# A change to a kernel

A Trainium2 kernel in raw Bass. Each change is traced through the code before it is run; then its result is given, and at the end why.

## The inputs

The reference program's inputs, by name, type and shape:

~~~text
dense_ctx: float32 [1024, 16]
ids: int32 [1024, 39]
tbl_0: float32 [12500, 16]
tbl_1: float32 [125000, 16]
tbl_2: float32 [1250, 16]
tbl_3: float32 [12500, 16]
tbl_4: float32 [12500, 16]
tbl_5: float32 [125000, 16]
tbl_6: float32 [12500, 16]
tbl_7: float32 [1250, 16]
tbl_8: float32 [1000, 16]
tbl_9: float32 [12500, 16]
tbl_10: float32 [125000, 16]
tbl_11: float32 [1250, 16]
tbl_12: float32 [12500, 16]
tbl_13: float32 [1250, 16]
tbl_14: float32 [125000, 16]
tbl_15: float32 [1000, 16]
tbl_16: float32 [12500, 16]
tbl_17: float32 [1250, 16]
tbl_18: float32 [1000, 16]
tbl_19: float32 [1000, 16]
tbl_20: float32 [1250, 16]
tbl_21: float32 [1000, 16]
tbl_22: float32 [1250, 16]
tbl_23: float32 [1000, 16]
tbl_24: float32 [125000, 16]
tbl_25: float32 [125000, 16]
tbl_26: float32 [1000, 16]
tbl_27: float32 [125000, 16]
tbl_28: float32 [125000, 16]
tbl_29: float32 [12500, 16]
tbl_30: float32 [1250, 16]
tbl_31: float32 [12500, 16]
tbl_32: float32 [1000, 16]
tbl_33: float32 [1000, 16]
tbl_34: float32 [12500, 16]
tbl_35: float32 [1250, 16]
tbl_36: float32 [125000, 16]
tbl_37: float32 [1250, 16]
tbl_38: float32 [1000, 16]
W_top1: float32 [272, 512]
b_top1: float32 [512]
W_top2: float32 [512, 256]
b_top2: float32 [256]
W_top3: float32 [256, 1]
L0_rec_W0: float32 [1521, 128]
L0_rec_W1: float32 [4992, 128]
~~~

## The kernel

This version passes the check below. Lines that stand in the diff are not repeated here, as marked.

~~~python
from contextlib import ExitStack
import numpy as np
# ... lines 3 to 8 stand in the diff
ALU = mybir.AluOpType
ACT = mybir.ActivationFunctionType
P = 128
BATCH = 1024
NF = 39
D = 16
NO = 128
ND = 16
H1, H2 = 512, 256
TILE = P
TILES = BATCH // TILE
STEP = 32
COLS = STEP * D
SPT = TILE // STEP
STEPS = BATCH // STEP
PAIR = 2 * TILE
PAIRS = BATCH // PAIR
SPP = PAIR // STEP
GROUPS = COLS // P
STRIPS = 2
OWNERS = 4
SHIFTS = NF // 2 + 1
ROWS = 3 * NF
# ... lines 32 to 39 stand in the diff
        m, j = row % NF, row // NF
        select[:, m, 0, row] = 1
        for c in range(CHUNKS):
            if row < KROWS[c]:
                select[:, (m + 3 * c + j) % NF, 1 + c, row] = 1
    stack = np.zeros((3, NF, NF), np.float32)
    stack[:, range(NF), range(NF)] = 1
    own = np.zeros((STRIPS, OWNERS, D, OWNERS), np.float32)
    own[:, range(OWNERS), :, range(OWNERS)] = 1
    return (select.reshape(ROWS, 1 + CHUNKS, ROWS), stack.reshape(ROWS, NF),
            own.reshape(P, OWNERS), np.eye(P, dtype=np.float32))
def build(nc, ids, tables, dense, w0a, w0b, w1, wt1, wt1d, wt2, wt3, b1, b2,
          select_d, stack_d, own_d, eye_d, out):
    with ExitStack() as ctx:
        def sb(name, shape, dt=F32):
            return ctx.enter_context(nc.sbuf_tensor(name, shape, dt))
        def bank(name, *shape):
            return ctx.enter_context(nc.psum_tensor(name, [P, *shape], F32))
        def sem(name):
            return ctx.enter_context(nc.semaphore(name))
        idx = sb("idx", [P, 2, NF], I32)
        select = sb("select", [P, 1 + CHUNKS, ROWS], BF16)
        stack = sb("stack", [P, NF], BF16)
        own = sb("own", [P, OWNERS])
        eye = sb("eye", [P, P])
        eye_bf = sb("eye_bf", [P, P], BF16)
        select_f = sb("select_f", [P, 1 + CHUNKS, ROWS])
# ... lines 67 to 74 stand in the diff
        wt3_sb = sb("wt3_sb", [P, H2 // P])
        b1_sb = sb("b1_sb", [P, H1 // P])
        b2_sb = sb("b2_sb", [P, H2 // P])
        dense_sb = sb("dense_sb", [P, PAIR])
        emb = sb("emb", [P, 2, NF, D])
        rest = sb("rest", [P, NF, D])
# ... lines 81 to 107 stand in the diff
        parts_ready = sem("parts_ready")
        parts_turned = sem("parts_turned")
        x3_ready = sem("x3_ready")
# ... lines 111 to 118 stand in the diff
        x1_turned = sem("x1_turned")
# ... lines 120 to 126 stand in the diff
        h2_done = sem("h2_done")
        h2_ready = sem("h2_ready")
        y_done = sem("y_done")
# ... lines 130 to 140 stand in the diff
            def load_idx(t, parity):
# ... lines 142 to 154 stand in the diff
            sp.dma_start(wt3_sb[:, :], wt3).then_inc(late_loaded, 16)
            sp.dma_start(b1_sb[:, :], b1).then_inc(late_loaded, 16)
            sp.dma_start(b2_sb[:, :], b2).then_inc(late_loaded, 16)
            def load_dense(k):
                sp.dma_start(dense_sb[0:ND, :], dense[:, bass.ds(k * PAIR, PAIR)]).then_inc(dense_loaded, 16)
            def store(k):
                sp.wait_ge(y_ready, k + 2)
                sp.dma_start(out[bass.ds(k * PAIR, PAIR), :].rearrange("b a -> a b"),
                             y[0:1, :]).then_inc(y_stored, 16)
            load_dense(0)
            with sp.Fori(0, PAIRS - 1) as k:
                for parity in range(2):
                    sp.wait_ge(gathered[parity], 16 * NF * (k + 1))
                    load_idx(2 * k + 2 + parity, parity)
                store(k)
                sp.wait_ge(y_stored, 16 * (k + 1))
                load_dense(k + 1)
            store(PAIRS - 1)
            sp.wait_ge(y_stored, 16 * PAIRS)
        @block.gpsimd
        def _(pool):
            def gather(k, parity):
                pool.wait_ge(idx_loaded[parity], 16 * k + 16)
                pool.nop(nofuse=True)
                for f in range(NF):
                    pool.indirect_dma_start(
                        emb[:, parity, f, :], None, tables[f],
                        bass.IndirectOffsetOnAxis(ap=idx[:, parity, f:f + 1].bitcast(U32), axis=0),
                    ).then_inc(gathered[parity], 16)
            gather(0, 0)
            gather(0, 1)
            with pool.Fori(1, PAIRS) as k:
                for parity in range(2):
                    pool.wait_ge(rest_ready, 2 * k + parity - 1)
                    gather(k, parity)
        @block.tensor
        def _(pe):
            def columns(j):
                u = j % SPP
                v = x3[0:ROWS, u // SPT, (u % SPT) * STEP:(u % SPT + 1) * STEP, :]
                return v.rearrange("p b d -> p (b d)")
            def turn_parts(t, half):
                if half == 0:
                    pe.wait_ge(parts_ready, t + 1)
                dst = work_ps[:, :].bitcast(BF16)
                for i in range(8):
                    last = nc.tensor.transpose(dst[0:ROWS, i * P:(i + 1) * P],
                                               parts[:, 8 * half + i, :, :].rearrange("p a m -> p (a m)"),
                                               eye_bf[:, :])
                last.then_inc(parts_turned, 1)
# ... lines 205 to 224 stand in the diff
                    last = nc.tensor.transpose(work_ps[:, g * P:(g + 1) * P],
                                               x1[:, j % 2, g * P:(g + 1) * P], eye[:, :])
                last.then_inc(x1_turned, 1)
            def turn_x(j):
                for g in range(GROUPS):
# ... lines 230 to 340 stand in the diff
                               work_ps[0:ROWS, :].bitcast(BF16).rearrange("p (d b) -> p d b", d=8)
                               ).then_inc(x3_ready, 1)
# ... lines 343 to 455 stand in the diff
            nc.vector.tensor_copy(select[0:ROWS, :, :], select_f[0:ROWS, :, :])
            for i in range(4):
# ... lines 458 to 478 stand in the diff
    nc = bacc.Bacc("TRN2", target_bir_lowering=False, num_devices=1)
    arrays = {}
    def given(name, a):
        name = "in_" + name
# ... lines 483 to 489 stand in the diff
    w0b = np.zeros((ROWS, CHUNKS, NO), np.float32)
    fields = np.arange(NF)
    for shift in range(SHIFTS):
        rows = slice((shift % 3) * NF, (shift % 3 + 1) * NF)
        w0a[rows, shift // 3] = w0[fields, (fields + shift) % NF]
        if shift:
            w0b[rows, shift // 3] = w0[(fields + shift) % NF, fields]
    wt1 = np.asarray(inputs["W_top1"])
    select, stack, own, eye = constants()
    args = [given("ids", ids), [given(f"tbl_{f}", inputs[f"tbl_{f}"]) for f in range(NF)],
            given("dense", np.asarray(inputs["dense_ctx"]).T),
            given("w0a", w0a), given("w0b", w0b), given("w1", inputs["L0_rec_W1"]),
            given("wt1", wt1[:2 * NO]), given("wt1d", wt1[2 * NO:]), given("wt2", inputs["W_top2"]),
            given("wt3", np.asarray(inputs["W_top3"]).reshape(H2 // P, P).T),
            given("b1", np.asarray(inputs["b_top1"]).reshape(H1 // P, P).T),
            given("b2", np.asarray(inputs["b_top2"]).reshape(H2 // P, P).T),
            given("select", select), given("stack", stack), given("own", own), given("eye", eye)]
    out = nc.dram_tensor("out_y", (BATCH, 1), F32, kind="ExternalOutput").ap()
    build(nc, *args, out)
    r = run_bass_kernel_spmd(nc, [arrays], core_ids=[0])
    return r.results[0]["out_y"]
~~~

## The check

Each version is built for the chip and then run in the instruction-level simulator with its race detector on. The run must end, and the outputs must be finite and agree with the reference within bounds. A version can fail by a data race, a semaphore race, a deadlock, NaN or inf, wrong values, a read of memory that it has not written, or a refusal by the build. The simulator fills memory that was never written with NaN and refuses most reads of bytes that still belong to an earlier tile.

## Change 1, to the kernel above

~~~diff
--- before.py
+++ after.py
@@ -3,6 +3,7 @@
 import concourse.bass as bass
 from concourse import mybir
 F32 = mybir.dt.float32
+F32R = mybir.dt.float32r
 BF16 = mybir.dt.bfloat16
 I32 = mybir.dt.int32
 U32 = mybir.dt.uint32
@@ -32,8 +33,14 @@
 CHUNKS = -(-SHIFTS // 3)
 KROWS = [min(SHIFTS - 3 * c, 3) * NF for c in range(CHUNKS)]
 NM = NF + 1
-ZBUFS = 4
+RING = 4
+AHEAD = 3
 LAG = 2
+SLICES = -(-NF // 2)
+ENTRIES = SPP * CHUNKS + SLICES
+HEAD = 4
+L2_STEP, L2_CHUNK = SPP + 1, 3
+assert ENTRIES % RING == 0 and SPP * CHUNKS % RING == 0 and HEAD >= LAG
 def constants():
     select = np.zeros((3, NF, 1 + CHUNKS, ROWS), np.float32)
     for row in range(ROWS):
@@ -67,8 +74,10 @@
         stack_f = sb("stack_f", [P, NF])
         ws_a = sb("ws_a", [P, CHUNKS, NO])
         ws_b = sb("ws_b", [P, CHUNKS, NO])
-        ws = sb("ws", [P, CHUNKS, NO])
-        w1_sb = sb("w1_sb", [P, NF, NO])
+        ws_h = sb("ws_h", [P, CHUNKS, NO], F32R)
+        ws_l = sb("ws_l", [P, CHUNKS, NO], F32R)
+        w1_h = sb("w1_h", [P, NF, NO], F32R)
+        w1_l = sb("w1_l", [P, NF, NO], F32R)
         wt1_sb = sb("wt1_sb", [P, 2, H1])
         wt1d_sb = sb("wt1d_sb", [P, H1])
         wt2_sb = sb("wt2_sb", [P, H1 // P, H2])
@@ -81,27 +90,33 @@
         parts = sb("parts", [P, D, 3, NF], BF16)
         x3 = sb("x3", [P, 2, TILE, D], BF16)
         first = sb("first", [P, 2, COLS])
-        z = sb("z", [P, ZBUFS, COLS])
+        ring_h = sb("ring_h", [P, RING, COLS], F32R)
+        ring_l = sb("ring_l", [P, RING, COLS], F32R)
         xb = sb("xb", [P, 4, GROUPS, OWNERS, NM])
         x1 = sb("x1", [P, 2, COLS])
         x1t = sb("x1t", [P, 2, GROUPS, NO])
         prod = sb("prod", [P, NM, PAIR])
+        out1 = sb("out1", [P, PAIR])
         out2 = sb("out2", [P, PAIR])
         h1 = sb("h1", [P, H1 // P, PAIR])
         h2 = sb("h2", [P, H2 // P, PAIR])
         y = sb("y", [1, PAIR])
-        second_ps = [bank(f"second_ps{i}", COLS) for i in range(2)]
+        w1_stage = prod[:, :, :].rearrange("p m b -> p (m b)")[:, 0:NF * NO]
+        z_ps = [bank(f"z_ps{i}", COLS) for i in range(RING)]
         work_ps = bank("work_ps", COLS)
         x1_ps = bank("x1_ps", COLS)
-        prod_ps = bank("prod_ps", 2 * STRIPS, 512)
+        prod_ps = bank("prod_ps", STRIPS, 512)
         idx_loaded = [sem(f"idx_loaded{i}") for i in range(2)]
         consts_loaded = sem("consts_loaded")
         ws_loaded = sem("ws_loaded")
+        w1_loaded = sem("w1_loaded")
         late_loaded = sem("late_loaded")
         dense_loaded = sem("dense_loaded")
         gathered = [sem(f"gathered{i}") for i in range(2)]
         consts_ready = sem("consts_ready")
-        ws_ready = sem("ws_ready")
+        ws_summed = sem("ws_summed")
+        weights_high = sem("weights_high")
+        weights_ready = sem("weights_ready")
         hi_ready = sem("hi_ready")
         rest_ready = sem("rest_ready")
         mid_ready = sem("mid_ready")
@@ -111,8 +126,10 @@
         first_picked = sem("first_picked")
         first_ready = sem("first_ready")
         second_picked = sem("second_picked")
-        z_ready = sem("z_ready")
-        z_used = sem("z_used")
+        z_made = sem("z_made")
+        high_ready = sem("high_ready")
+        low_ready = sem("low_ready")
+        entry_used = sem("entry_used")
         x_turned = sem("x_turned")
         xb_ready = sem("xb_ready")
         x1_ready = sem("x1_ready")
@@ -120,7 +137,7 @@
         x1t_ready = sem("x1t_ready")
         prod_done = sem("prod_done")
         prod_ready = sem("prod_ready")
-        out2_done = sem("out2_done")
+        out1_ready = sem("out1_ready")
         out2_ready = sem("out2_ready")
         h1_done = sem("h1_done")
         h1_ready = sem("h1_ready")
@@ -130,11 +147,25 @@
         y_ready = sem("y_ready")
         y_stored = sem("y_stored")
         CONSTS = 4
-        LATE = 7
+        LATE = 6
         def has(s, low=0):
             return not isinstance(s, int) or low <= s < STEPS
-        def opens_tile(s, j):
-            return j % SPT == SPT - 1 and has(s + 1)
+        def opens_tile(k, j):
+            return j % SPT == SPT - 1 and has(SPP * k + j + 1)
+        def entry(k, j, c):
+            return ENTRIES * k + CHUNKS * j + c + (SLICES if (j, c) > (L2_STEP, L2_CHUNK) else 0)
+        def slice_entry(k, q):
+            if isinstance(k, int):
+                return entry(k, SPP - 1, CHUNKS - 1) + 1 + q
+            return entry(k, L2_STEP, L2_CHUNK) + 1 + q
+        def slice_slot(k, q):
+            return slice_entry(k if isinstance(k, int) else 0, q) % RING if isinstance(k, int) \
+                else (CHUNKS * L2_STEP + L2_CHUNK + 1 + q) % RING
+        def before(k, j, c, back):
+            at = CHUNKS * j + c - back
+            if at < 0:
+                return None
+            return k, at // CHUNKS, at % CHUNKS
         block = ctx.enter_context(nc.Block())
         @block.sync
         def _(sp):
@@ -142,13 +173,14 @@
                 sp.dma_start(idx[:, parity, :], ids[:, bass.ds(t * NF, NF)]).then_inc(idx_loaded[parity], 16)
             load_idx(0, 0)
             load_idx(1, 1)
+            sp.dma_start(ws_a[0:ROWS, :, :], w0a).then_inc(ws_loaded, 16)
+            sp.dma_start(ws_b[0:ROWS, :, :], w0b).then_inc(ws_loaded, 16)
+            sp.dma_start(w1_stage.rearrange("p (m o) -> p m o", o=NO),
+                         w1.rearrange("(m n) o -> n m o", n=NO)).then_inc(w1_loaded, 16)
             sp.dma_start(eye[:, :], eye_d).then_inc(consts_loaded, 16)
             sp.dma_start(select_f[0:ROWS, :, :], select_d).then_inc(consts_loaded, 16)
             sp.dma_start(stack_f[0:ROWS, :], stack_d).then_inc(consts_loaded, 16)
             sp.dma_start(own[:, :], own_d).then_inc(consts_loaded, 16)
-            sp.dma_start(ws_a[0:ROWS, :, :], w0a).then_inc(ws_loaded, 16)
-            sp.dma_start(ws_b[0:ROWS, :, :], w0b).then_inc(ws_loaded, 16)
-            sp.dma_start(w1_sb[:, :, :], w1.rearrange("(m n) o -> n m o", n=NO)).then_inc(late_loaded, 16)
             sp.dma_start(wt1_sb[:, :, :], wt1.rearrange("(c p) h -> p c h", p=P)).then_inc(late_loaded, 16)
             sp.dma_start(wt1d_sb[0:ND, :], wt1d).then_inc(late_loaded, 16)
             sp.dma_start(wt2_sb[:, :, :], wt2.rearrange("(c p) h -> p c h", p=P)).then_inc(late_loaded, 16)
@@ -205,20 +237,21 @@
             def pick_first(j):
                 nc.tensor.matmul(work_ps[0:ROWS, :], select[0:ROWS, 0, :], columns(j),
                                  start=True, stop=True).then_inc(first_picked, 1)
-            def pick_second(s, j, c):
-                n = CHUNKS * s + c
-                if not isinstance(n, int) or n >= 2:
-                    pe.wait_ge(z_ready, n - 1)
-                nc.tensor.matmul(second_ps[(CHUNKS * j + c) % 2][0:KROWS[c], :],
+            def pick_second(j, c):
+                nc.tensor.matmul(z_ps[(CHUNKS * j + c) % RING][0:KROWS[c], :],
                                  select[0:ROWS, 1 + c, 0:KROWS[c]], columns(j),
                                  start=True, stop=True).then_inc(second_picked, 1)
-            def layer1(s, j, c):
-                pe.wait_ge(z_ready, CHUNKS * s + c + 1)
+            def three_passes(dst, w_high, w_low, high, low, start, stop):
+                nc.tensor.matmul(dst, w_high, high, start=start, stop=False)
+                nc.tensor.matmul(dst, w_high, low, start=False, stop=False)
+                return nc.tensor.matmul(dst, w_low, high, start=False, stop=stop)
+            def layer1(k, j, c):
+                s, n, slot, rows = SPP * k + j, entry(k, j, c), (CHUNKS * j + c) % RING, slice(0, KROWS[c])
+                pe.wait_ge(low_ready, n + 1)
                 if c == 0 and has(s, 1):
                     pe.wait_ge(x1_ready, s)
-                nc.tensor.matmul(x1_ps[:, :], ws[0:KROWS[c], c, :],
-                                 z[0:KROWS[c], (CHUNKS * j + c) % ZBUFS, :],
-                                 start=(c == 0), stop=(c == CHUNKS - 1)).then_inc(z_used, 1)
+                three_passes(x1_ps[:, :], ws_h[rows, c, :], ws_l[rows, c, :], ring_h[rows, slot, :],
+                             ring_l[rows, slot, :], c == 0, c == CHUNKS - 1).then_inc(entry_used, 1)
             def turn_x1(s, j):
                 pe.wait_ge(x1_ready, s + 1)
                 for g in range(GROUPS):
@@ -230,111 +263,154 @@
                     last = nc.tensor.matmul(work_ps[:, g * NF:(g + 1) * NF], columns(j)[:, g * P:(g + 1) * P],
                                             stack[0:ROWS, :], start=True, stop=True)
                 last.then_inc(x_turned, 1)
-            def multiply_layers(s, j):
-                pe.wait_ge(x1t_ready, s + 1)
-                pe.wait_ge(xb_ready, s + 1)
-                if has(s, 1):
-                    pe.wait_ge(prod_ready, s)
-                for g in range(GROUPS):
+            def multiply_layers(s, j, half):
+                if half == 0:
+                    pe.wait_ge(x1t_ready, s + 1)
+                    pe.wait_ge(xb_ready, s + 1)
+                if half == 1 or has(s, 1):
+                    pe.wait_ge(prod_ready, 2 * s + half)
+                for i in range(2):
+                    g = 2 * half + i
                     for q in range(STRIPS):
                         r = slice(64 * q, 64 * q + 64)
-                        at = (g % 2) * OWNERS * NM
-                        last = nc.tensor.matmul(prod_ps[:, 2 * q + g // 2, at:at + OWNERS * NM],
+                        last = nc.tensor.matmul(prod_ps[:, q, i * OWNERS * NM:(i + 1) * OWNERS * NM],
                                                 x1t[r, j % 2, g, :],
                                                 xb[r, j % 4, g, :, :].rearrange("p b m -> p (b m)"),
                                                 start=True, stop=True)
                 last.then_inc(prod_done, 1)
+            def layer2(k):
+                pe.wait_ge(prod_ready, 2 * (SPP * k + SPP))
+                for q in range(SLICES):
+                    pe.wait_ge(low_ready, slice_entry(k, q) + 1)
+                    fields = min(2, NF - 2 * q)
+                    for i in range(fields):
+                        m, slot, b = 2 * q + i, slice_slot(k, q), slice(i * PAIR, (i + 1) * PAIR)
+                        last = three_passes(prod_ps[:, 0, 0:PAIR], w1_h[:, m, :], w1_l[:, m, :],
+                                            ring_h[:, slot, b], ring_l[:, slot, b], m == 0, m == NF - 1)
+                    last.then_inc(entry_used, 1)
+            def mlp1(k, half):
+                if half == 0:
+                    pe.wait_ge(dense_loaded, 16 * k + 16)
+                    pe.wait_ge(out1_ready, k + 1)
+                    pe.wait_ge(out2_ready, k + 1)
+                for i in range(2):
+                    o = prod_ps[:, half, i * PAIR:(i + 1) * PAIR]
+                    cols = slice((2 * half + i) * P, (2 * half + i + 1) * P)
+                    nc.tensor.matmul(o, wt1_sb[:, 0, cols], out1[:, :], start=True, stop=False)
+                    nc.tensor.matmul(o, wt1d_sb[0:ND, cols], dense_sb[0:ND, :], start=False, stop=False)
+                    last = nc.tensor.matmul(o, wt1_sb[:, 1, cols], out2[:, :], start=False, stop=True)
+                last.then_inc(h1_done, 1)
+            def mlp2(k):
+                pe.wait_ge(h1_ready, 2 * k + 2)
+                for j in range(H2 // P):
+                    for i in range(H1 // P):
+                        last = nc.tensor.matmul(prod_ps[:, 0, j * PAIR:(j + 1) * PAIR],
+                                                wt2_sb[:, i, j * P:(j + 1) * P], h1[:, i, :],
+                                                start=(i == 0), stop=(i == H1 // P - 1))
+                last.then_inc(h2_done, 1)
+            def mlp3(k):
+                pe.wait_ge(h2_ready, k + 1)
+                for j in range(H2 // P):
+                    last = nc.tensor.matmul(prod_ps[0:1, 1, 0:PAIR], wt3_sb[:, j:j + 1], h2[:, j, :],
+                                            start=(j == 0), stop=(j == H2 // P - 1))
+                last.then_inc(y_done, 1)
             def step(k, j):
                 s = SPP * k + j
                 tile = 2 * k + j // SPT
                 for c in range(CHUNKS):
-                    if c + 1 < CHUNKS:
-                        pick_second(s, j, c + 1)
+                    if c + AHEAD < CHUNKS:
+                        pick_second(j, c + AHEAD)
                     elif has(s + 1):
-                        if opens_tile(s, j):
+                        if c + AHEAD == CHUNKS and opens_tile(k, j):
                             pe.wait_ge(x3_ready, 2 * tile + 4)
-                        pick_second(s + 1, j + 1, 0)
+                        pick_second(j + 1, c + AHEAD - CHUNKS)
                     if c == 0 and has(s, LAG):
-                        if j == LAG:
+                        if j == L2_STEP + 1:
+                            pe.wait_ge(out2_ready, k + 1)
+                        elif j == L2_STEP + 2:
+                            pe.wait_ge(h1_ready, 2 * k + 2)
+                        elif j == HEAD:
                             pe.wait_ge(y_ready, k + 1)
-                        multiply_layers(s - LAG, j - LAG)
-                    layer1(s, j, c)
+                        multiply_layers(s - LAG, j - LAG, 0)
+                    if c == 2 and has(s, LAG):
+                        multiply_layers(s - LAG, j - LAG, 1)
+                    layer1(k, j, c)
                     if c == 0 and has(s, 1):
-                        pe.wait_ge(first_ready, s + 1)
+                        pe.wait_ge(xb_ready, s)
                         turn_x1(s - 1, j - 1)
-                    if c == 1:
-                        if has(s, 1):
+                    if c == 1 and opens_tile(k, j):
+                        pe.wait_ge(x1t_ready, s)
+                        turn_parts(tile + 1, 0)
+                    if c == 2 and opens_tile(k, j):
+                        pe.wait_ge(x3_ready, 2 * tile + 3)
+                        turn_parts(tile + 1, 1)
+                    if c == 3 and has(s + 1):
+                        if opens_tile(k, j):
+                            pe.wait_ge(x3_ready, 2 * tile + 4)
+                        elif has(s, 1):
                             pe.wait_ge(x1t_ready, s)
                         else:
                             pe.wait_ge(first_ready, s + 1)
+                        pick_first(j + 1)
+                    if c == 4:
+                        if has(s + 1):
+                            pe.wait_ge(first_ready, s + 2)
+                        else:
+                            pe.wait_ge(x1t_ready, s)
                         turn_x(j)
-                    if c == 3 and opens_tile(s, j):
-                        pe.wait_ge(xb_ready, s + 1)
-                        turn_parts(tile + 1, 0)
-                    if c == 4 and opens_tile(s, j):
-                        pe.wait_ge(x3_ready, 2 * tile + 3)
-                        turn_parts(tile + 1, 1)
-                    if c == 5 and has(s + 1):
-                        if opens_tile(s, j):
-                            pe.wait_ge(x3_ready, 2 * tile + 4)
-                        else:
-                            pe.wait_ge(xb_ready, s + 1)
-                        pick_first(j + 1)
-            def layer2(k):
-                pe.wait_ge(prod_ready, SPP * k + SPP)
-                for m in range(NF):
-                    last = nc.tensor.matmul(prod_ps[:, 0, 0:PAIR], w1_sb[:, m, :], prod[:, m, :],
-                                            start=(m == 0), stop=(m == NF - 1))
-                last.then_inc(out2_done, 1)
-            def mlp(k):
-                pe.wait_ge(dense_loaded, 16 * k + 16)
-                for i in range(H1 // P):
-                    o = prod_ps[:, 1 + i // 2, (i % 2) * PAIR:(i % 2 + 1) * PAIR]
-                    cols = slice(i * P, (i + 1) * P)
-                    nc.tensor.matmul(o, wt1_sb[:, 0, cols], prod[:, NF, :], start=True, stop=False)
-                    nc.tensor.matmul(o, wt1d_sb[0:ND, cols], dense_sb[0:ND, :], start=False, stop=False)
-                    if i == 0:
-                        pe.wait_ge(out2_ready, k + 1)
-                    last = nc.tensor.matmul(o, wt1_sb[:, 1, cols], out2[:, :], start=False, stop=True)
-                last.then_inc(h1_done, 1)
-                pe.wait_ge(h1_ready, k + 1)
-                for j in range(H2 // P):
-                    for i in range(H1 // P):
-                        last = nc.tensor.matmul(prod_ps[:, 3, j * PAIR:(j + 1) * PAIR],
-                                                wt2_sb[:, i, j * P:(j + 1) * P], h1[:, i, :],
-                                                start=(i == 0), stop=(i == H1 // P - 1))
-                last.then_inc(h2_done, 1)
-                pe.wait_ge(h2_ready, k + 1)
-                for j in range(H2 // P):
-                    last = nc.tensor.matmul(prod_ps[0:1, 0, 0:PAIR], wt3_sb[:, j:j + 1], h2[:, j, :],
-                                            start=(j == 0), stop=(j == H2 // P - 1))
-                last.then_inc(y_done, 1)
+                    if (j, c) == (L2_STEP, L2_CHUNK):
+                        layer2(k)
+                    if (j, c) == (L2_STEP + 1, 3):
+                        pe.wait_ge(prod_ready, 2 * (s - LAG) + 2)
+                        mlp1(k, 0)
+                    if (j, c) == (L2_STEP + 1, 4):
+                        mlp1(k, 1)
+                    if (j, c) == (L2_STEP + 2, 3):
+                        pe.wait_ge(prod_ready, 2 * (s - LAG) + 2)
+                        mlp2(k)
+                    if (j, c) == (L2_STEP + 2, 4):
+                        mlp3(k)
             pe.wait_ge(consts_ready, 1)
             turn_parts(0, 0)
             pe.wait_ge(x3_ready, 1)
             turn_parts(0, 1)
             pe.wait_ge(x3_ready, 2)
             pick_first(0)
-            pick_second(0, 0, 0)
-            pe.wait_ge(ws_ready, 1)
-            for j in range(LAG):
+            for c in range(AHEAD):
+                pick_second(0, c)
+            pe.wait_ge(weights_ready, 2)
+            for j in range(HEAD):
                 step(0, j)
             pe.wait_ge(late_loaded, 16 * LATE)
             with pe.Fori(0, PAIRS - 1) as k:
-                for j in range(LAG, LAG + SPP):
+                for j in range(HEAD, HEAD + SPP):
                     step(k, j)
-                layer2(k)
-                mlp(k)
-            for j in range(LAG, SPP):
+            for j in range(HEAD, SPP):
                 step(PAIRS - 1, j)
             end = STEPS - 1
-            multiply_layers(end - 1, SPP - 2)
+            multiply_layers(end - 1, SPP - 2, 0)
+            pe.wait_ge(xb_ready, end + 1)
             turn_x1(end, SPP - 1)
-            multiply_layers(end, SPP - 1)
+            multiply_layers(end - 1, SPP - 2, 1)
+            multiply_layers(end, SPP - 1, 0)
+            multiply_layers(end, SPP - 1, 1)
             layer2(PAIRS - 1)
-            mlp(PAIRS - 1)
+            mlp1(PAIRS - 1, 0)
+            mlp1(PAIRS - 1, 1)
+            mlp2(PAIRS - 1)
+            mlp3(PAIRS - 1)
         @block.scalar
         def _(act):
+            def copy_hi(t, parity, k):
+                act.wait_ge(gathered[parity], 16 * NF * (k + 1))
+                if has(t, 1):
+                    act.wait_ge(parts_turned, 2 * t)
+                nc.scalar.copy(parts[:, :, 0, :], emb[:, parity, :, :].rearrange("p m d -> p d m")
+                               ).then_inc(hi_ready, 1)
+            def copy_mid(t):
+                act.wait_ge(rest_ready, t + 1)
+                nc.scalar.copy(parts[:, :, 1, :], rest[:, :, :].rearrange("p m d -> p d m")
+                               ).then_inc(mid_ready, 1)
             def copy_parts(t, parity, half):
                 act.wait_ge(parts_turned, 2 * t + half + 1)
                 nc.scalar.copy(x3[0:ROWS, parity, :, 8 * half:8 * half + 8].rearrange("p b d -> p d b"),
@@ -343,113 +419,179 @@
             def copy_first(s, j):
                 act.wait_ge(first_picked, s + 1)
                 nc.scalar.copy(first[0:ROWS, j % 2, :], work_ps[0:ROWS, :]).then_inc(first_ready, 1)
-            def copy_x1(s, j):
-                act.wait_ge(z_used, CHUNKS * s + CHUNKS)
+            def round_high(k, j, c):
+                m, n, rows = SPP * CHUNKS * k + CHUNKS * j + c, entry(k, j, c), slice(0, KROWS[c])
+                act.wait_ge(z_made, m + 1)
+                if not isinstance(n, int) or n >= RING:
+                    act.wait_ge(entry_used, n - RING + 1)
+                slot = (CHUNKS * j + c) % RING
+                nc.scalar.copy(ring_h[rows, slot, :], z_ps[slot][rows, :]).then_inc(high_ready, 1)
+            def round_slice(k, q):
+                n, fields = slice_entry(k, q), min(2, NF - 2 * q)
+                act.wait_ge(entry_used, n - RING + 1)
+                nc.scalar.copy(ring_h[:, slice_slot(k, q), 0:fields * PAIR],
+                               prod[:, 2 * q:2 * q + fields, :].rearrange("p m b -> p (m b)")
+                               ).then_inc(high_ready, 1)
+            def copy_x1(s, k, j):
+                act.wait_ge(entry_used, entry(k, j, CHUNKS - 1) + 1)
                 nc.scalar.copy(x1[:, j % 2, :], x1_ps[:, :]).then_inc(x1_ready, 1)
-            def copy_prod(s, j):
-                act.wait_ge(prod_done, s + 1)
-                b = (j % SPP) * STEP
-                nc.scalar.copy(prod[:, :, b:b + STEP].rearrange("p m (q b) -> p q b m", q=2 * STRIPS),
-                               prod_ps[:, :, 0:2 * OWNERS * NM].rearrange("p q (b m) -> p q b m", m=NM)
-                               ).then_inc(prod_ready, 1)
             def copy_x1t(s, j):
                 act.wait_ge(x1_turned, s + 1)
                 nc.scalar.copy(x1t[:, j % 2, :, :].rearrange("p g n -> p (g n)"),
                                work_ps[:, :]).then_inc(x1t_ready, 1)
+            def spread_x(s, j):
+                act.wait_ge(x_turned, s + 1)
+                for b in range(OWNERS):
+                    last = nc.scalar.activation(xb[:, j % 4, :, b, 0:NF],
+                                                work_ps[:, 0:GROUPS * NF].rearrange("p (g m) -> p g m", g=GROUPS),
+                                                ACT.Copy, scale=own[:, b:b + 1])
+                last.then_inc(xb_ready, 1)
+            def copy_prod(s, j, half):
+                act.wait_ge(prod_done, 2 * s + half + 1)
+                b = (j % SPP) * STEP + half * (STEP // 2)
+                nc.scalar.copy(prod[:, :, b:b + STEP // 2].rearrange("p m (q b) -> p q b m", q=STRIPS),
+                               prod_ps[:, :, 0:2 * OWNERS * NM].rearrange("p q (b m) -> p q b m", m=NM)
+                               ).then_inc(prod_ready, 1)
+            def slices(k):
+                act.wait_ge(prod_ready, 2 * (SPP * k + SPP))
+                nc.scalar.copy(out1[:, :], prod[:, NF, :]).then_inc(out1_ready, 1)
+                for q in range(SLICES):
+                    round_slice(k, q)
             def step(k, j):
                 s = SPP * k + j
                 tile = 2 * k + j // SPT
-                if has(s, 1):
-                    copy_x1(s - 1, j - 1)
-                if has(s, LAG):
-                    copy_prod(s - LAG, j - LAG)
-                if has(s, 1):
-                    copy_x1t(s - 1, j - 1)
-                if opens_tile(s, j):
-                    copy_parts(tile + 1, (j // SPT + 1) % 2, 0)
-                    copy_parts(tile + 1, (j // SPT + 1) % 2, 1)
-                if has(s + 1):
-                    copy_first(s + 1, j + 1)
+                nxt = j // SPT + 1
+                for c in range(CHUNKS):
+                    round_high(k, j, c)
+                    if c == 0 and has(s, 1):
+                        copy_x1(s - 1, k, j - 1)
+                    if c == 0 and opens_tile(k, j):
+                        copy_mid(tile + 1)
+                    if c == 1 and has(s, LAG):
+                        copy_prod(s - LAG, j - LAG, 0)
+                    if c == 2 and has(s, 1):
+                        copy_x1t(s - 1, j - 1)
+                    if c == 3 and has(s, LAG):
+                        copy_prod(s - LAG, j - LAG, 1)
+                    if c == 3 and opens_tile(k, j):
+                        copy_parts(tile + 1, nxt % 2, 0)
+                    if c == 4 and opens_tile(k, j):
+                        copy_parts(tile + 1, nxt % 2, 1)
+                    if c == 5 and has(s + 1):
+                        copy_first(s + 1, j + 1)
+                    if c == 5 and opens_tile(k, j + 1):
+                        copy_hi(tile + 1, nxt % 2, k + nxt // 2)
+                    if c == 6:
+                        spread_x(s, j)
+                    if (j, c) == (L2_STEP, L2_CHUNK):
+                        slices(k)
+            act.wait_ge(ws_summed, 1)
+            nc.scalar.copy(ws_h[0:ROWS, :, :], ws_a[0:ROWS, :, :]).then_inc(weights_high, 1)
+            act.wait_ge(w1_loaded, 16)
+            nc.scalar.copy(w1_h[:, :, :].rearrange("p m o -> p (m o)"), w1_stage).then_inc(weights_high, 1)
+            copy_hi(0, 0, 0)
+            copy_mid(0)
             copy_parts(0, 0, 0)
             copy_parts(0, 0, 1)
             copy_first(0, 0)
-            for j in range(LAG):
+            for j in range(HEAD):
                 step(0, j)
             with act.Fori(0, PAIRS - 1) as k:
-                for j in range(LAG, LAG + SPP):
+                for j in range(HEAD, HEAD + SPP):
                     step(k, j)
-            for j in range(LAG, SPP):
+            for j in range(HEAD, SPP):
                 step(PAIRS - 1, j)
             end = STEPS - 1
-            copy_x1(end, SPP - 1)
-            copy_prod(end - 1, SPP - 2)
+            copy_x1(end, PAIRS - 1, SPP - 1)
+            copy_prod(end - 1, SPP - 2, 0)
             copy_x1t(end, SPP - 1)
-            copy_prod(end, SPP - 1)
+            copy_prod(end - 1, SPP - 2, 1)
+            copy_prod(end, SPP - 1, 0)
+            copy_prod(end, SPP - 1, 1)
+            slices(PAIRS - 1)
         @block.vector
         def _(dve):
-            def split(t, parity, part, k):
-                src = emb[:, parity, :, :].rearrange("p m d -> p d m")
-                left = rest[:, :, :].rearrange("p m d -> p d m")
-                if part == 0:
-                    dve.wait_ge(gathered[parity], 16 * NF * (k + 1))
-                    if has(t, 1):
-                        dve.wait_ge(parts_turned, 2 * t)
-                    nc.vector.tensor_copy(parts[:, :, 0, :], src).then_inc(hi_ready, 1)
-                elif part == 1:
-                    dve.wait_ge(hi_ready, t + 1)
-                    nc.vector.tensor_tensor(left, src, parts[:, :, 0, :], ALU.subtract).then_inc(rest_ready, 1)
-                elif part == 2:
-                    dve.wait_ge(rest_ready, t + 1)
-                    nc.vector.tensor_copy(parts[:, :, 1, :], left).then_inc(mid_ready, 1)
-                else:
-                    dve.wait_ge(mid_ready, t + 1)
-                    nc.vector.tensor_tensor(parts[:, :, 2, :], left, parts[:, :, 1, :],
-                                            ALU.subtract).then_inc(parts_ready, 1)
-            def multiply_fields(s, j, c):
-                n = CHUNKS * s + c
-                dve.wait_ge(second_picked, n + 1)
+            def split_rest(t, parity):
+                dve.wait_ge(hi_ready, t + 1)
+                nc.vector.tensor_tensor(rest[:, :, :].rearrange("p m d -> p d m"),
+                                        emb[:, parity, :, :].rearrange("p m d -> p d m"),
+                                        parts[:, :, 0, :], ALU.subtract).then_inc(rest_ready, 1)
+            def split_lo(t):
+                dve.wait_ge(mid_ready, t + 1)
+                nc.vector.tensor_tensor(parts[:, :, 2, :], rest[:, :, :].rearrange("p m d -> p d m"),
+                                        parts[:, :, 1, :], ALU.subtract).then_inc(parts_ready, 1)
+            def multiply_fields(k, j, c):
+                dve.wait_ge(second_picked, SPP * CHUNKS * k + CHUNKS * j + c + 1)
                 if c == 0:
-                    dve.wait_ge(first_ready, s + 1)
-                if not isinstance(n, int) or n >= ZBUFS:
-                    dve.wait_ge(z_used, n - ZBUFS + 1)
-                nc.vector.tensor_tensor(z[0:KROWS[c], n_static(j, c) % ZBUFS, :],
-                                        second_ps[n_static(j, c) % 2][0:KROWS[c], :],
-                                        first[0:KROWS[c], j % 2, :], ALU.mult).then_inc(z_ready, 1)
-            def n_static(j, c):
-                return CHUNKS * j + c
-            def spread_x(s, j):
-                dve.wait_ge(x_turned, s + 1)
-                for b in range(OWNERS):
-                    last = nc.vector.tensor_scalar(xb[:, j % 4, :, b, 0:NF],
-                                                   work_ps[:, 0:GROUPS * NF].rearrange("p (g m) -> p g m", g=GROUPS),
-                                                   own[:, b:b + 1], None, ALU.mult)
-                last.then_inc(xb_ready, 1)
+                    dve.wait_ge(first_ready, SPP * k + j + 1)
+                bank_ps = z_ps[(CHUNKS * j + c) % RING][0:KROWS[c], :]
+                nc.vector.tensor_tensor(bank_ps, bank_ps, first[0:KROWS[c], j % 2, :],
+                                        ALU.mult).then_inc(z_made, 1)
+            def take_low(k, j, c):
+                slot, rows = (CHUNKS * j + c) % RING, slice(0, KROWS[c])
+                dve.wait_ge(high_ready, entry(k, j, c) + 1)
+                nc.vector.tensor_tensor(ring_l[rows, slot, :], z_ps[slot][rows, :],
+                                        ring_h[rows, slot, :], ALU.subtract).then_inc(low_ready, 1)
+            def slices(k):
+                for q in range(SLICES):
+                    n, slot, fields = slice_entry(k, q), slice_slot(k, q), min(2, NF - 2 * q)
+                    dve.wait_ge(high_ready, n + 1)
+                    nc.vector.tensor_tensor(ring_l[:, slot, 0:fields * PAIR],
+                                            prod[:, 2 * q:2 * q + fields, :].rearrange("p m b -> p (m b)"),
+                                            ring_h[:, slot, 0:fields * PAIR],
+                                            ALU.subtract).then_inc(low_ready, 1)
+            def copy_out2(k):
+                dve.wait_ge(entry_used, slice_entry(k, SLICES - 1) + 1)
+                nc.vector.tensor_copy(out2[:, :], prod_ps[:, 0, 0:PAIR]).then_inc(out2_ready, 1)
+            def relu1(k, half):
+                dve.wait_ge(h1_done, 2 * k + half + 1)
+                for i in range(2):
+                    last = nc.vector.tensor_scalar(h1[:, 2 * half + i, :],
+                                                   prod_ps[:, half, i * PAIR:(i + 1) * PAIR],
+                                                   b1_sb[:, 2 * half + i:2 * half + i + 1], 0.0,
+                                                   ALU.add, ALU.max)
+                last.then_inc(h1_ready, 1)
+            def relu2(k):
+                dve.wait_ge(h2_done, k + 1)
+                for i in range(H2 // P):
+                    last = nc.vector.tensor_scalar(h2[:, i, :], prod_ps[:, 0, i * PAIR:(i + 1) * PAIR],
+                                                   b2_sb[:, i:i + 1], 0.0, ALU.add, ALU.max)
+                last.then_inc(h2_ready, 1)
+            def copy_y(k):
+                dve.wait_ge(y_done, k + 1)
+                nc.vector.tensor_copy(y[0:1, :], prod_ps[0:1, 1, 0:PAIR]).then_inc(y_ready, 1)
             def step(k, j):
                 s = SPP * k + j
                 tile = 2 * k + j // SPT
+                nxt = j // SPT + 1
                 for c in range(CHUNKS):
-                    multiply_fields(s, j, c)
-                    if c < 4 and opens_tile(s, j):
-                        later = j // SPT + 1
-                        split(tile + 1, later % 2, c, k + later // 2)
-                    if c == 2:
-                        spread_x(s, j)
-            def mlp(k):
-                dve.wait_ge(out2_done, k + 1)
-                nc.vector.tensor_copy(out2[:, :], prod_ps[:, 0, 0:PAIR]).then_inc(out2_ready, 1)
-                dve.wait_ge(h1_done, k + 1)
-                for i in range(H1 // P):
-                    last = nc.vector.tensor_scalar(h1[:, i, :], prod_ps[:, 1 + i // 2, (i % 2) * PAIR:(i % 2 + 1) * PAIR],
-                                                   b1_sb[:, i:i + 1], 0.0, ALU.add, ALU.max)
-                last.then_inc(h1_ready, 1)
-                dve.wait_ge(h2_done, k + 1)
-                for i in range(H2 // P):
-                    last = nc.vector.tensor_scalar(h2[:, i, :], prod_ps[:, 3, i * PAIR:(i + 1) * PAIR],
-                                                   b2_sb[:, i:i + 1], 0.0, ALU.add, ALU.max)
-                last.then_inc(h2_ready, 1)
-                dve.wait_ge(y_done, k + 1)
-                nc.vector.tensor_copy(y[0:1, :], prod_ps[0:1, 0, 0:PAIR]).then_inc(y_ready, 1)
+                    multiply_fields(k, j, c)
+                    late = before(k, j, c, 2)
+                    if late is not None:
+                        take_low(*late)
+                        if late[1:] == (L2_STEP, L2_CHUNK):
+                            slices(k)
+                    if c == 6 and opens_tile(k, j + 1):
+                        split_rest(tile + 1, nxt % 2)
+                    if c == 1 and opens_tile(k, j):
+                        split_lo(tile + 1)
+                    if (j, c) == (L2_STEP, 6):
+                        copy_out2(k)
+                    if (j, c) == (L2_STEP + 1, 5):
+                        relu1(k, 0)
+                    if (j, c) == (L2_STEP + 1, 6):
+                        relu1(k, 1)
+                    if (j, c) == (L2_STEP + 2, 5):
+                        relu2(k)
+                    if (j, c) == (L2_STEP + 2, 6):
+                        copy_y(k)
             nc.vector.memset(y[0:1, :], 0.0).then_inc(y_ready, 1)
+            dve.wait_ge(ws_loaded, 32)
+            nc.vector.tensor_tensor(ws_a[0:ROWS, :, :], ws_a[0:ROWS, :, :], ws_b[0:ROWS, :, :],
+                                    ALU.add).then_inc(ws_summed, 1)
+            dve.wait_ge(weights_high, 1)
+            nc.vector.tensor_tensor(ws_l[0:ROWS, :, :], ws_a[0:ROWS, :, :], ws_h[0:ROWS, :, :],
+                                    ALU.subtract).then_inc(weights_ready, 1)
             dve.wait_ge(consts_loaded, 16 * CONSTS)
             nc.vector.tensor_copy(eye_bf[:, :], eye[:, :])
             nc.vector.tensor_copy(stack[0:ROWS, :], stack_f[0:ROWS, :])
@@ -458,21 +600,28 @@
                 for g in range(GROUPS):
                     last = nc.vector.tensor_copy(xb[:, i, g, :, NF], own[:, :])
             last.then_inc(consts_ready, 1)
-            dve.wait_ge(ws_loaded, 32)
-            nc.vector.tensor_tensor(ws[0:ROWS, :, :], ws_a[0:ROWS, :, :], ws_b[0:ROWS, :, :],
-                                    ALU.add).then_inc(ws_ready, 1)
-            for part in range(4):
-                split(0, 0, part, 0)
-            for j in range(LAG):
+            dve.wait_ge(weights_high, 2)
+            nc.vector.tensor_tensor(w1_l[:, :, :].rearrange("p m o -> p (m o)"), w1_stage,
+                                    w1_h[:, :, :].rearrange("p m o -> p (m o)"),
+                                    ALU.subtract).then_inc(weights_ready, 1)
+            split_rest(0, 0)
+            split_lo(0)
+            for j in range(HEAD):
                 step(0, j)
             dve.wait_ge(late_loaded, 16 * LATE)
             with dve.Fori(0, PAIRS - 1) as k:
-                for j in range(LAG, LAG + SPP):
+                for j in range(HEAD, HEAD + SPP):
                     step(k, j)
-                mlp(k)
-            for j in range(LAG, SPP):
+            for j in range(HEAD, SPP):
                 step(PAIRS - 1, j)
-            mlp(PAIRS - 1)
+            for c in range(CHUNKS - 2, CHUNKS):
+                take_low(PAIRS - 1, SPP - 1, c)
+            slices(PAIRS - 1)
+            copy_out2(PAIRS - 1)
+            relu1(PAIRS - 1, 0)
+            relu1(PAIRS - 1, 1)
+            relu2(PAIRS - 1)
+            copy_y(PAIRS - 1)
 def kernel(**inputs):
     import concourse.bacc as bacc
     from concourse.bass_utils import run_bass_kernel_spmd
@@ -483,7 +632,7 @@
         arrays[name] = np.ascontiguousarray(a)
         return nc.dram_tensor(name, arrays[name].shape, mybir.dt.from_np(arrays[name].dtype),
                               kind="ExternalInput").ap()
-    ids = np.asarray(inputs["ids"]).reshape(TILES, SPT, STRIPS, GROUPS, OWNERS, NF)
+    ids = np.asarray(inputs["ids"]).reshape(TILES, P // 16, STRIPS, 2, OWNERS, NF)
     ids = ids.transpose(1, 3, 2, 4, 0, 5).reshape(P, TILES * NF)
     w0 = np.asarray(inputs["L0_rec_W0"]).reshape(NF, NF, NO)
     w0a = np.zeros((ROWS, CHUNKS, NO), np.float32)
~~~

### Trace

**Step 1, the diff in its order.**
- Constants: F32R, RING 4, AHEAD 3, SLICES 20, ENTRIES 76, HEAD 4, L2_STEP 9, L2_CHUNK 3.
- Buffers: ws, w1_sb and z become high/low pairs in F32R. out1 is added. w1_stage aliases prod. z_ps takes four banks, prod_ps two.
- Semaphores: w1_loaded, ws_summed, weights_high, weights_ready, z_made, high_ready, low_ready, entry_used, out1_ready. LATE is 6.
- SP: weight loads move forward.
- PE: picks run three ahead, three-pass matmuls, halves of multiply_layers, layer2 and MLP placed inside steps 9 to 11.
- ACT: rounding, copy_hi, copy_mid, spread_x, half copies.
- DVE: in-place product, take_low, slices, MLP pieces.
- Host: ids are permuted differently.

**Step 2, space.** PSUM: z_ps 4, work_ps 1, x1_ps 1, prod_ps 2, so 8 of 8 banks. SBUF growth is 8192 + 19968 + 3584 + 1024 = 32768 bytes. The buffers visible or implied by shape sum near 181000 bytes, against about 212992 usable. Not close to the limit.

**Step 3, ring numbering.** SPP is 8, CHUNKS is 7 and 56 + 20 = 76; both asserted multiples of 4 hold. entry(k,9,3) = 76k+66. Slices take 76k+67 to 76k+86, and (9,4) is 76k+87. Its slot is 67 % 4 = 3, and 87 % 4 = 3. (11,6) is 76k+103; the next trip's (4,0) is 76(k+1)+28 = 76k+104. For the last pair, (7,6) is 283 and slices begin at 284, slot 0, as `slice_entry % RING` gives. DVE's `before` at (4,0) names (3,5), entry 76k+26; the previous trip's (11,5) is the same number and slot 2. Numbering is continuous.

**Step 4, can PE overwrite a z_ps bank still in use?** pick m+3 reuses the bank of m-1. PE has already run `pe.wait_ge(low_ready, n + 1)` for m-1, and take_low is that bank's last reader. ACT's read precedes it through high_ready. The in-place DVE product has one PSUM input and a 4-byte output, legal by the Trainium skill's PSUM page. take_low's read of a DVE write is ordered through z_made, ACT and high_ready, as its VectorE page's DRAIN warning requires.

**Step 5, ring_h and ring_l reuse.** round_high waits `entry_used, n - RING + 1`, so the matmuls on that slot finished. take_low follows high_ready. Slices use the same rule. For slice 70 the wait is 67, layer1(9,3), whose low part DVE makes at (9,5) before its slices. Its pick 68 was issued at PE (9,2). No cycle there.

**Step 6, do the delayed lows deadlock a step?** layer1(c) needs DVE's product c+2, whose pick was issued at c-1. PE c=4 waits first_ready s+2. ACT copies that at c=5 after round_high(5), which itself needs only product 5 (picked at c=2) and entry_used for an older entry. All these producers are reachable.

**Step 7, opening a tile, j = 7 or 11.** ACT copy_hi at c=5 of the prior step, DVE split_rest at c=6, copy_mid at c=0, split_lo at c=1, PE turn_parts half 0 at c=1. Half 1 at c=2 waits x3_ready 2·tile+3, given by ACT c=3. Before it, ACT needs product 3 (picked at PE c=0) and prod_done from half 1, which PE issued earlier in c=2. pick_first at c=3 waits 2·tile+4, which ACT gives at c=4. It moves. At (10,5), nxt=3: tile 2k+3, parity 1, gathered count for k+2. SP loads idx 2k+3 before store(k), and Pool waits for idx_loaded and rest_ready 2k+2, so the pipelined store does not block it.

**Step 8, work_ps.** turn_x1 waits xb_ready s, turn_parts waits x1t_ready s, pick_first waits x1t_ready or x3_ready, turn_x waits first_ready s+2. Each wait names the ACT read of the previous contents. At s=31 turn_x waits x1t_ready 31, then turn_x1(31) waits xb_ready 32.

**Step 9, prod_ps and MLP.** layer2(k) waits prod_ready 16k+16, given by ACT at (9,3). copy_out2 at DVE (9,6) waits entry 76k+86 used. PE's (10,0) multiply waits out2_ready. mlp1 waits both halves copied; relu1 of bank 0 overlaps only PE's bank 1. (11,0) waits h1_ready 2k+2. At (11,4) layer1 needs take_low from DVE (11,6), after relu2, whose mlp2 was issued at (11,3). Then copy_y waits mlp3, which PE reaches after that low. The next j=4 waits y_ready k+2. No cycle and no bank overlap. In multiply_layers, row tile q always writes bank q, so two row tiles never share one.

**Step 10, prod and its alias.** w1_stage is read by ACT and DVE. PE waits `weights_ready, 2` before any step, so the first copy_prod follows both. The next pair's copy_prod at (10,1) follows prod_done, which PE gives after all of layer2, so slice reads are finished. out1 is likewise rewritten only after mlp1.

**Step 11, spread across ACT.** own is not waited for directly, but x_turned follows PE's consts_ready, which follows DVE's consts_loaded wait. xb[s%4] was last read at step s-2. SP sends four constants, two ws, one w1 and six late loads, matching 64, 32, 16 and 96.

**Step 12, values.** Column b in copy_prod runs half, strip, i, owner. The host axes are (step,half), strip, i, owner, transposed to (step,half), i, strip, owner. With g = 2·half + i this matches the partition order group, strip, owner; dense and out keep natural order. Three passes drop only low·low, a tiny term. KROWS is 117 and finally 78, with the same rows read and written. Whether the builder takes every F32R operand the Trainium skill does not say; every matmul F32R operand is written as F32R by ACT or DVE, and widths are 512 or 256.

**Step 13, weighing.** No fault was found. The riskiest new access is the in-place use of z_ps with picks three ahead, closed by `pe.wait_ge(low_ready, n + 1)`; next is the slice insertion, closed by entry_used. What remains is F32R acceptance and precision. The forecast is a pass.

Verdict before the run: it passes the check (chance of passing: 85 in 100).

### Result

The version passed the check.

## Why change 1 passed

A near version deadlocked:

~~~text
DeadlockException: Deadlock detected!
simulate(): machine quiescent with 13 timeline(s) still parked — deadlock:
  Core 0: ACT waits for PE, PE waits for ACT.
  The program has branches, so an instruction said to be still to come may never run.
  Core 0: ACT is stuck at I-2978 (TensorCopy, kernel.py:440): entry_used (Sem125) is 89 and must be >= 90. PE I-905 (Matmult, kernel.py:248) adds 1 on each pass of its loop, and PE is stuck in that loop at I-1602; 121 more instructions would add to it.
[cut]
~~~

From that version to this one:

~~~diff
--- before.py
+++ after.py
@@ -139,5 +139,4 @@
         prod_ready = sem("prod_ready")
         out1_ready = sem("out1_ready")
-        out2_done = sem("out2_done")
         out2_ready = sem("out2_ready")
         h1_done = sem("h1_done")
@@ -289,7 +288,5 @@
                         last = three_passes(prod_ps[:, 0, 0:PAIR], w1_h[:, m, :], w1_l[:, m, :],
                                             ring_h[:, slot, b], ring_l[:, slot, b], m == 0, m == NF - 1)
-                        if i == fields - 1 and q < SLICES - 1:
-                            last.then_inc(entry_used, 1)
-                last.then_inc(out2_done, 1)
+                    last.then_inc(entry_used, 1)
             def mlp1(k, half):
                 if half == 0:
@@ -545,5 +542,5 @@
                                             ALU.subtract).then_inc(low_ready, 1)
             def copy_out2(k):
-                dve.wait_ge(out2_done, k + 1)
+                dve.wait_ge(entry_used, slice_entry(k, SLICES - 1) + 1)
                 nc.vector.tensor_copy(out2[:, :], prod_ps[:, 0, 0:PAIR]).then_inc(out2_ready, 1)
             def relu1(k, half):
~~~

The riskiest place is the counting on `entry_used`. Waits use absolute entry numbers, so each of the 76 entries per pair must increment exactly once. In `layer2`, `last.then_inc(entry_used, 1)` runs once per slice, so slices 67 to 86 of the first pair bring the count to 87. `copy_out2` waits for `slice_entry(k, SLICES - 1) + 1` = 87.

The near version increments only when `q < SLICES - 1`. The last slice signals `out2_done` instead, so the pair gives 75 increments.

The message fits. After `layer1` of step 9, c = 6 (entry 89), the count should be 90 but is 89. ACT's wait for 90 is likely `copy_x1` of that step, which waits for `entry(k, j, CHUNKS - 1) + 1` = 89 + 1. PE at (10, 0) likely waits for `x1_ready`, which only that copy raises, before it can run the next `layer1` and increment again. That closes the cycle "ACT waits for PE, PE waits for ACT".

The rule comes from the code's numbering. The message confirms the missing count.

The trace in hindsight. The forecast was right. Steps 3 and 5 decide it: continuous entry numbers and waits derived from them. The gap is on the producer side: step 3 finds "Numbering is continuous" for the waited-for entries, and step 9 uses "waits entry 76k+86 used". No step quotes the slice's `last.then_inc(entry_used, 1)` or counts 20 increments, the very line on which the near version fails. Recounted: 56 from `layer1` plus 20 from `layer2` give 76. The result settles step 12's open doubt, acceptance of the F32R operands and their precision, for the build and the simulator only; a chip was not run. No step rests on a guess at left-out lines.

To carry over. Where several kinds of work share one semaphore and waits use absolute entry numbers, count the increments of every kind per trip, the last item included, and compare the sum with the numbering's stride.
